# A change to a kernel

A Trainium2 kernel in raw Bass. Each change is traced through the code before it is run; then its result is given, and at the end why.

## The kernel

This version passes the check below. Parts that the changes do not touch are left out, as marked.

~~~python
import itertools
from contextlib import ExitStack
import concourse.bass as bass
import numpy as np
from concourse import mybir
F32 = mybir.dt.float32
F32R = mybir.dt.float32r
BF16 = mybir.dt.bfloat16
ALU = mybir.AluOpType
ACT = mybir.ActivationFunctionType
AX = mybir.AxisListType
P = 128
HI, LO = 0, 1
PASSES = ((HI, HI), (HI, LO), (LO, HI))
D = 512
C = D // P
H = 16
HD = D // H
HG = P // HD
G = H // HG
F = 128
TB = 512
TT = TB // P
# ... lines 24 to 28 left out
FE = 256
UNITS = E + 2
# ... lines 31 to 36 stand in the diff
    return stage[:, n * C * D:(n + 1) * C * D].rearrange("p (c n) -> p c n", c=C)
def x3_slot(stage, n):
    first = UNIT + n % X3_SLOTS * X3_PART
    return stage[:, first:first + X3_PART]
# ... lines 41 to 43 left out
def constants():
    ident = np.eye(P, dtype=np.float32)
    quad = np.arange(P) // HD
    key = np.arange(P) % HD
# ... lines 48 to 67 left out
def decoder_kernel(nc, a, out):
    NB = a["x"].shape[0]
    BLK = a["x"].shape[1] // TB
    NBLK = NB * BLK
    x_blk = a["x"].rearrange("b (k t p) d -> (b k) p t d", t=TT, p=P)
    out_bat = out.rearrange("b (n p) d -> b p n d", p=P)
    x2_dram = nc.dram_tensor("x2_scratch", [NBLK, P, TT * D], F32).ap()
    q_dram = nc.dram_tensor("q_scratch", [NBLK, 2, HD, H * TB], F32).ap()
    x1_dram = nc.dram_tensor("x1_scratch", [NBLK, P, TT * D], F32).ap()
    xq_dram = nc.dram_tensor("xq_scratch", [NBLK, 2, P, C * TB], F32).ap()
    x3_dram = nc.dram_tensor("x3_scratch", [NBLK, P, C * TB], F32).ap()
    with ExitStack() as whole:
        ident = whole.enter_context(nc.sbuf_tensor("ident", [P, P], F32))
        half = whole.enter_context(nc.sbuf_tensor("half", [P, TT], F32))
        stage = whole.enter_context(nc.sbuf_tensor("stage", [P, 3 * C * D], F32))
        with ExitStack() as linear:
            kv_w = linear.enter_context(nc.sbuf_tensor("kv_w", [P, NB, H, HD], F32))
            ks_w = linear.enter_context(nc.sbuf_tensor("ks_w", [P, NB, H, HD], F32))
# ... lines 86 to 93 stand in the diff
    cols = slice(g * HG * TB, (g + 1) * HG * TB)
# ... lines 95 to 101 stand in the diff
    KP_SLOTS, KP_BANKS, BANKS = 6, 4, 3
    MM = C * len(PASSES)
    PARTS = 2
    K3_DMAS, Q_DMAS = 3 * HG, 2 * HG
# ... lines 106 to 122 left out
    def plan(i):
        units = [(key, n) for key in body_jobs(i) for n in range(length(key))]
        steps = []
        for g in range(G):
            part = units[len(units) * g // G:len(units) * (g + 1) // G]
            pieces = []
            for key, group in itertools.groupby(part, lambda unit: unit[0]):
                ns = [n for _, n in group]
                pieces.append((key, ns[0], ns[-1] + 1))
            steps.append(pieces)
# ... lines 133 to 141 stand in the diff
    JOBS += [(1, "KV"), (1, "KS")]
    POS = {key: n for n, key in enumerate(JOBS)}
    ACT_AT, DVE_AT, n_act, n_dve = {}, {}, 0, 0
    for key in JOBS:
        n_act += key[1] in ("T", "Q", "K", "V")
        n_dve += key[1] != "V"
        ACT_AT[key], DVE_AT[key] = n_act, n_dve
    with ExitStack() as ctx:
        def sb(name, shape, dt=F32):
# ... lines 151 to 157 stand in the diff
        v = sb("v", [P, 2, TT, D])
        kp = sb("kp", [P, KP_SLOTS, HG * F])
# ... lines 160 to 167 left out
        pk = [ctx.enter_context(nc.psum_tensor(f"pr_pk{n}", [P, 512], F32)) for n in range(KP_BANKS)]
        p_kv = ctx.enter_context(nc.psum_tensor("pr_p_kv", [P, 512], F32))
        w_in, x_in = [sem(f"w_in{n}") for n in range(3)], sem("x_in")
        q_out, k3_in = [sem(f"q_out{n}") for n in range(PARTS)], [sem(f"k3_in{n}") for n in range(PARTS)]
        f_in, next_in, const_in, const_set = sem("f_in"), sem("next_in"), sem("const_in"), sem("const_set")
        zero_set = sem("zero_set")
        w_hi, w_lo, f_hi, f_lo = sem("w_hi"), sem("w_lo"), sem("f_hi"), sem("f_lo")
        filled, act_read, dve_read = sem("filled"), sem("act_read"), sem("dve_read")
        kp_full, relu_set, e_set, kp_set = sem("kp_full"), sem("relu_set"), sem("e_set"), sem("kp_set")
        stats_set, aggr_set, var_set = sem("stats_set"), sem("aggr_set"), sem("var_set")
        rstd_set, xn_set = sem("rstd_set"), sem("xn_set")
        kv_step, ks_step, kv_taken, sums_set = sem("kv_step"), sem("ks_step"), sem("kv_taken"), sem("sums_set")
# ... lines 180 to 187 stand in the diff
            def _(sp):
                def load_x(m):
                    if m:
                        sp.wait_ge(filled, POS[(m - 1, "T", TT - 1)] + 1)
                    sp.dma_start(x[:], x_blk[m]).then_inc(x_in, 16)
                def queries_out(m, part):
                    sp.wait_ge(dve_read, DVE_AT[(m, "Q", 2 * part + 1)])
                    groups = slice(2 * part, 2 * part + 2)
                    for s in (HI, LO):
                        for j in range(HG):
                            sp.dma_start(q_dram[m, s].rearrange("d (g j t) -> d g j t", g=G, j=HG)[:, groups, j],
                                         kq[j * HD:(j + 1) * HD, s, groups].bitcast(F32)).then_inc(q_out[part], 16)
                def keys_out(m, part):
                    sp.wait_ge(dve_read, DVE_AT[(m, "K", 2 * part + 1)])
                    if m:
                        sp.wait_ge(kp_full, STEPS * (m - 1) + TT * (2 * part + 2))
# ... lines 204 to 210 left out
                sp.dma_start(ident[:], a["ident"]).then_inc(const_in, 16)
                w_src = a["w_qkv"].rearrange("(c p) (n d) -> p c n d", p=P, n=3)
                for n in range(3):
                    sp.dma_start(staged(stage, n), w_src[:, :, n]).then_inc(w_in[n], 16)
                sp.dma_start(kp[0:3 * HD, 0:G].rearrange("p a f -> p (a f)"), a["features3"]).then_inc(f_in, 16)
                load_x(1)
                for i in range(-1, NBLK - 1):
# ... lines 218 to 222 left out
                    if i == 0:
                        sp.wait_ge(w_lo, 3)
                        sp.dma_start(staged(stage, 1), a["w_out"].rearrange("(c p) n -> p c n", p=P)).then_inc(next_in, 16)
# ... lines 226 to 237 stand in the diff
            @block.gpsimd
            def _(pool):
# ... lines 240 to 242 left out
                nc.gpsimd.memset(ks_w[:], 0.0).then_inc(zero_set, 1)
# ... lines 244 to 248 left out
                reciprocal_std(1)
                pool.wait_ge(zero_set, 1)
# ... lines 251 to 257 stand in the diff
                        nc.gpsimd.tensor_tensor(part, part, slot(step), ALU.add).then_inc(ks_step, 1)
                        if n == 2 * TT - 1 and i + 2 < NBLK:
                            reciprocal_std(i + 2)
            @block.scalar
# ... lines 262 to 268 stand in the diff
                    if kind == "T":
                        nc.scalar.copy(xt[:, HI, :, n * P:(n + 1) * P],
                                       bank_of(key)[:].rearrange("p (c n) -> p c n", c=C)).then_inc(act_read, 1)
                    elif kind == "V":
                        if m >= 2:
                            act.wait_ge(kv_step, STEPS * (m - 1))
                        nc.scalar.copy(v[:, m % 2, n], bank_of(key)[:]).then_inc(act_read, 1)
                    else:
                        if kind == "Q" and m:
                            act.wait_ge(k3_in[n // 2], 16 * K3_DMAS * k_before_q(m))
                        if kind == "K" and m < LAST:
                            act.wait_ge(q_out[n // 2], 16 * Q_DMAS * (m + 1))
                        elif kind == "K":
                            act.wait_ge(k3_in[n // 2], 16 * K3_DMAS * m)
                        nc.scalar.copy(kq[:, HI, n], bank_of(key)[:]).then_inc(act_read, 1)
                split_w(0)
                for t in range(TT):
                    take((0, "T", t))
                split_w(1)
# ... lines 288 to 307 stand in the diff
                        for key in jobs[:1]:
                            take(key)
                        for step in steps[2:]:
# ... lines 311 to 322 stand in the diff
                        dve.wait_ge(x_in, 16 * (m + 1))
                    nc.vector.bn_stats(stats[:, t], x[:, t]).then_inc(stats_set, 1)
                def variance(m):
# ... lines 326 to 330 left out
                    nc.vector.tensor_scalar(mv[:, :, 1], mv[:, :, 1], EPS, None, ALU.add).then_inc(var_set, 1)
# ... lines 332 to 335 left out
                def take(key):
                    kind, n = key[1:]
                    dve.wait_ge(act_read, ACT_AT[key])
                    if kind == "T":
                        part = slice(n * P, (n + 1) * P)
                        nc.vector.tensor_tensor(xt[:, LO, :, part], bank_of(key)[:].rearrange("p (c n) -> p c n", c=C),
                                                xt[:, HI, :, part].bitcast(F32), ALU.subtract).then_inc(dve_read, 1)
                    else:
                        nc.vector.tensor_tensor(kq[:, LO, n], bank_of(key)[:], kq[:, HI, n].bitcast(F32),
                                                ALU.subtract).then_inc(dve_read, 1)
                def take_kv(b):
                    dve.wait_ge(kv_step, STEPS * BLK * (b + 1))
                    if b:
                        dve.wait_ge(filled, POS[(b - 1, "KV")] + 1)
                    nc.vector.tensor_copy(kv_sum[:], p_kv[:]).then_inc(kv_taken, 1)
                def kv_out(b):
                    dve.wait_ge(filled, POS[(b, "KV")] + 1)
                    nc.vector.tensor_copy(kv_w[:, b].rearrange("p h d -> p (h d)"), bank_of((b, "KV"))[:])\
                        .then_inc(dve_read, 1)
                def ks_out(b):
                    if b == 0:
                        dve.wait_ge(zero_set, 2)
                    dve.wait_ge(filled, POS[(b, "KS")] + 1)
                    flat = ks_w[:, b].rearrange("p h d -> p (h d)")
                    for j in range(HG):
# ... lines 361 to 370 stand in the diff
                            kv_out(key[0])
                        elif key[1] == "KS":
                            ks_out(key[0])
                        elif key[1] != "V":
# ... lines 375 to 382 left out
                for t in range(TT):
                    take((0, "T", t))
                split_w(1)
                split_w(2)
                dve.wait_ge(f_hi, 1)
# ... lines 388 to 398 stand in the diff
                        take_all(first)
                        for step in steps[2:]:
                            feature(step)
# ... lines 402 to 404 left out
                                norm(i + 2, t)
                        if g == 1 and i + 2 < NBLK:
# ... lines 407 to 414 stand in the diff
            def _(pe):
                def bank_free(key):
                    n = POS[key] - BANKS
                    if n >= 0 and JOBS[n][1] == "V":
                        pe.wait_ge(act_read, ACT_AT[JOBS[n]])
                    elif n >= 0:
                        pe.wait_ge(dve_read, DVE_AT[JOBS[n]])
                def piece(key, lo, hi):
                    kind = key[1]
# ... lines 424 to 427 left out
                    for n in range(lo, hi):
# ... lines 429 to 433 left out
                        elif kind == "KS":
                            if n % HG == 0:
                                pe.wait_ge(ks_step, STEPS * (BLK * (key[0] + 1) - 1) + TT * (n // HG + 1))
                            mm = nc.tensor.matmul(out[:, 2 * n:2 * n + 2], ks_sum[:, key[0], n * F:(n + 1) * F], ones[:],
                                                  start=True, stop=True, skip_group_check=True)
                        else:
                            c, (s, m) = n // 3, PASSES[n % 3]
# ... lines 441 to 450 stand in the diff
                def ready(key):
                    m, kind = key[:2]
                    if kind == "T":
                        pe.wait_ge(xn_set, TT * m + key[2] + 1)
                    elif kind == "KV":
                        pe.wait_ge(kv_taken, m + 1)
                    elif kind != "KS":
                        if kind == ("Q" if m < LAST else "K") and key[2] == 0:
# ... lines 459 to 482 stand in the diff
                    if first and i:
                        pe.wait_ge(kv_taken, i // BLK)
                    for j in range(HG):
                        h = g * HG + j
                        mm = nc.tensor.matmul(p_kv[j * HD:(j + 1) * HD, g * F:(g + 1) * F],
                                              v[:, i % 2, t, h * HD:(h + 1) * HD], slot(step)[:, j * F:(j + 1) * F],
                                              start=first, stop=last, skip_group_check=True)
                    mm.then_inc(kv_step, 1)
                pe.wait_ge(const_in, 16)
# ... lines 492 to 516 stand in the diff
        1: [("XQ", 1, 0, 12)],
        2: [("R", 0), ("R", 1), ("R", 2), ("R", 3), ("XQ", 2, 0, 12)],
# ... lines 519 to 527 left out
    JOBS = []
# ... lines 529 to 534 left out
    POS = {key: n for n, key in enumerate(JOBS)}
    with ExitStack() as ctx:
        def sb(name, shape, dt=F32):
            return ctx.enter_context(nc.sbuf_tensor("li_" + name, shape, dt))
# ... lines 539 to 545 stand in the diff
        bq = sb("bq", [P, C])
        x = sb("x", [P, TT, D])
# ... lines 548 to 554 stand in the diff
        xq = sb("xq", [P, 2, 2, TB], F32R)
# ... lines 556 to 559 left out
        h_bank = [ctx.enter_context(nc.psum_tensor(f"li_h_bank{n}", [P, 512], F32)) for n in range(HBANKS)]
        bank = [ctx.enter_context(nc.psum_tensor(f"li_bank{n}", [P, 512], F32)) for n in range(BANKS)]
# ... lines 562 to 564 left out
        wo_hi, wo_lo, wq_hi, wq_lo = sem("wo_hi"), sem("wo_lo"), sem("wq_hi"), sem("wq_lo")
        x_in, x1_out = sem("x_in"), sem("x1_out")
        xq_out = [sem(f"xq_out{n}") for n in range(2)]
        h_full, bent_set, exp_set, qp_set = sem("h_full"), sem("bent_set"), sem("exp_set"), sem("qp_set")
# ... lines 569 to 571 left out
        num_full, num_taken = sem("num_full"), sem("num_taken")
# ... lines 573 to 578 left out
        TAKEN = {"XQ": xq_taken, "R": r_taken, "O": o_taken, "T": turn_lo}
# ... lines 580 to 596 stand in the diff
                    sp.dma_start(xq_dram[m].rearrange("s p n -> p s n")[:, :, g * TB:(g + 1) * TB],
                                 xq[:, g % 2].bitcast(F32)).then_inc(xq_out[g % 2], 16)
                sp.dma_start(spread_raw.rearrange("p g n -> p (g n)"), a["spread"]).then_inc(const_in, 16)
# ... lines 600 to 607 stand in the diff
                    if i >= 0 and i + 2 < NBLK and s in (2, 4, 6, 7):
                        load_q(i + 2, (2, 4, 6, 7).index(s))
                    if now and s == 6:
                        sp.wait_ge(o_taken, TT * (i + 1))
                        sp.dma_start(x1_dram[i], x[:].rearrange("p t d -> p (t d)")).then_inc(x1_out, 16)
                    if now and s == 7 and i + 1 < NBLK:
                        sp.wait_ge(x1_out, 16 * (i + 1))
                        sp.wait_ge(xn_set, TT * (i + 1))
                        sp.dma_start(x[:], x_blk[i + 1]).then_inc(x_in, 16)
                    if i == 0 and s == 7:
                        sp.wait_ge(wo_lo, 1)
                        sp.wait_ge(wq_lo, 1)
                        for n, name in enumerate(("WkT", "WvT", "WoT")):
                            sp.dma_start(staged(stage, n), a[name].rearrange("(c p) n -> p c n", p=P)).then_inc(next_in, 16)
# ... lines 622 to 627 left out
            def _(pool):
# ... lines 629 to 635 left out
                def reciprocal_low(i, n):
                    cols = slice(n * TB // 2, (n + 1) * TB // 2)
# ... lines 638 to 658 left out
            def _(act):
# ... lines 660 to 672 left out
                def reciprocal_high(i, n):
                    cols = slice(n * TB // 2, (n + 1) * TB // 2)
                    act.wait_ge(recip_set, 2 * i + n + 1)
                    nc.scalar.copy(rec[:, HI, cols], den[:, 1, cols]).then_inc(rec_hi, 1)
                def normalised(i, g):
# ... lines 678 to 680 left out
                    nc.scalar.copy(u_att[:, HI, g], num[:, g]).then_inc(norm_hi, 1)
                def turned(i, t):
# ... lines 683 to 685 left out
                    nc.scalar.copy(u_ln[:, HI, :, t * P:(t + 1) * P],
                                   bank_of(i, "T", t)[:].rearrange("p (c n) -> p c n", c=C)).then_inc(turn_hi, 1)
                def query(m, g):
# ... lines 689 to 692 left out
                    act.wait_ge(xq_full, G * m + g + 1)
# ... lines 694 to 722 stand in the diff
                            take_den(i)
# ... lines 724 to 732 left out
                    if now and s == 2:
                        for g in range(G):
# ... lines 735 to 748 stand in the diff
                        turned(i, 3)
                turns(slot)
            @block.vector
            def _(dve):
                def reciprocal(i, n):
                    cols = slice(n * TB // 2, (n + 1) * TB // 2)
                    dve.wait_ge(den_set, i + 1)
                    nc.vector.reciprocal(den[:, 1, cols], den[:, 0, cols]).then_inc(recip_set, 1)
# ... lines 757 to 760 left out
                def add_out(i, t):
# ... lines 762 to 771 left out
                    nc.vector.tensor_scalar(mv[:, t, 1:2], mv[:, t, 1:2], EPS, None, ALU.add).then_inc(aggr_set, 1)
# ... lines 773 to 779 left out
                def turned(i, t):
                    part = slice(t * P, (t + 1) * P)
# ... lines 782 to 797 stand in the diff
                def query(m, g):
                    dve.wait_ge(xq_hi, G * m + g + 1)
                    nc.vector.scalar_tensor_tensor(xq[:, g % 2, LO], bank_of(m, "XQ", g)[:], bq[:, g:g + 1],
                                                   xq[:, g % 2, HI].bitcast(F32), ALU.add, ALU.subtract)\
                        .then_inc(xq_taken, 1)
                def slot(i, s, ahead, now, behind):
                    first, second = [(lambda h=h: head(i + 1, h)) if ahead else (lambda: None)
# ... lines 805 to 808 left out
                    if s == 1 and now:
# ... lines 810 to 817 stand in the diff
                        normalise(i, 0)
                    first()
# ... lines 820 to 835 left out
                    if s == 2 and now:
# ... lines 837 to 843 stand in the diff
                    if i == 0 and s == 3:
                        dve.wait_ge(wq_hi, 1)
                        nc.vector.tensor_tensor(wq[:, LO], staged(stage, 2), wq[:, HI].bitcast(F32), ALU.subtract)\
# ... lines 847 to 855 left out
            def _(pe):
                def bank_free(key):
                    n = POS[key] - BANKS
                    if n >= 0:
# ... lines 860 to 866 stand in the diff
                        pe.wait_ge(qp_set, n - HBANKS + 1)
# ... lines 868 to 875 stand in the diff
                        mm = nc.tensor.matmul(p_den[j * HD:(j + 1) * HD, :], ks_w[:, b // BLK, HG * g + j], slot_of(j),
                                              start=(g == 0), stop=(g == G - 1), skip_group_check=True)
# ... lines 878 to 883 left out
                    mm.then_inc(num_full, 1)
# ... lines 885 to 925 left out
                def slot(i, s, ahead, now, behind):
                    for h in range(PER * s, PER * (s + 1) if ahead else 0):
                        head(i + 1, h)
                    for job in PLAN[s]:
                        m = block_of(i, job)
                        if m is None:
                            continue
                        {"XQ": queries, "ND": attend_group, "R": spread_out, "O": out_proj, "T": transposes}[job[0]](
                            m, *job[1:])
# ... lines 935 to 941 left out
def attend_cross(nc, a, NB, BLK, x1_dram, xq_dram, x2_dram, x3_dram, ident, half, stage):
    SU = HG + 1
    SLOTS = 2 * SU
    NBLK = NB * BLK
    QRING = 6
    K3 = 3 * HD
    ROWS = K3 + 1
# ... lines 949 to 952 left out
    ahead = lambda i, g: mx(i + 1, g) if i + 1 < NBLK else []
# ... lines 954 to 966 left out
    LAST_JOBS = [(NBLK - 1, kind, n) for kind in ("R", "O", "T") for n in range(G)]
    JOBS = [key for i in range(NBLK) for key in turn_jobs(i, 2, 5)] + LAST_JOBS
    VECTOR_JOBS = [key for i in range(NBLK) for key in turn_jobs(i, 3, MU) if key[1] not in ("T", "MT")] + LAST_JOBS[:-TT]
    POS = {key: n for n, key in enumerate(JOBS)}
    BANKS, SBANKS = 3, 2
# ... lines 972 to 974 left out
    with ExitStack() as ctx:
        def sb(name, shape, dt=F32):
            return ctx.enter_context(nc.sbuf_tensor("cr_" + name, shape, dt))
        def sem(name):
            return ctx.enter_context(nc.semaphore("cr_" + name))
        wo = sb("wo", [P, 2, C, D], F32R)
# ... lines 981 to 990 left out
        q3 = sb("q3", [ROWS, QRING, HG, TB], F32R)
# ... lines 992 to 1007 left out
        bank = [ctx.enter_context(nc.psum_tensor(f"cr_bank{n}", [P, 512], F32)) for n in range(BANKS)]
# ... lines 1009 to 1011 left out
        w_hi, w_lo, const_in, late_in, zero_set = sem("w_hi"), sem("w_lo"), sem("const_in"), sem("late_in"), sem("zero_set")
# ... lines 1013 to 1016 left out
        q_in = [sem(f"q_in{n}") for n in range(QRING)]
        filled, dve_read, act_read, s_full, s_read = (sem("filled"), sem("dve_read"), sem("act_read"), sem("s_full"),
                                                      sem("s_read"))
        heads_used, num_full, num_taken = sem("heads_used"), sem("num_full"), sem("num_taken")
# ... lines 1021 to 1041 left out
                def load_q(i, g):
                    n = G * i + g
                    if n >= QRING:
                        sp.wait_ge(s_full, SU * (n - QRING + 1))
                    src = xq_dram[i].rearrange("s (j d) (g t) -> s d g j t", j=HG, g=G)
                    for r, s in enumerate((HI, LO, HI)):
                        sp.dma_start(q3[r * HD:(r + 1) * HD, n % QRING].bitcast(F32), src[s, :, g]).then_inc(q_in[n % QRING], 16)
# ... lines 1049 to 1149 left out
                def weights(i, g, lo=0, hi=SU):
                    n = G * i + g
                    if n >= 2 and lo == 0:
                        if (n - 2) % G == G - 1:
                            act.wait_ge(num_full, n - 1)
                        else:
                            act.wait_ge(heads_used, (G - 1) * ((n - 2) // G) + (n - 2) % G + 1)
                    for j in range(lo, hi):
                        act.wait_ge(s_full, SU * n + j + 1)
                        nc.scalar.activation(ring[:, SU * (n % 2) + j], s_bank[(SU * n + j) % SBANKS][:], ACT.Exp,
                                             scale=float(HD) ** -0.5).then_inc(s_read, 1)
# ... lines 1161 to 1418 left out
                def slot(i, g, j):
                    return ring[:, SU * ((G * i + g) % 2) + j]
# ... lines 1421 to 1560 left out
def experts(nc, a, NB, BLK, x2_dram, x3_dram, out_bat, ident, stage):
    HALVES = NB * BLK // 2
    STEPS = HALVES * UNITS
# ... lines 1564 to 1566 left out
    TILES = 2 * TT
# ... lines 1568 to 1570 left out
    JOBS = [("LG", 0, 0), ("LG", 0, 1)]
# ... lines 1572 to 1578 left out
    POS = {key: n for n, key in enumerate(JOBS)}
    def done(n, f, j):
        return 2 * MULS * n + MULS * f + j + 1
    with ExitStack() as ctx:
        def sb(name, shape, dt=F32):
            return ctx.enter_context(nc.sbuf_tensor("ex_" + name, shape, dt))
        def sem(name):
            return ctx.enter_context(nc.semaphore("ex_" + name))
# ... lines 1587 to 1619 left out
        sum_set, w_hi, w_lo, wd_hi, wd_lo = sem("sum_set"), sem("w_hi"), sem("w_lo"), sem("wd_hi"), sem("wd_lo")
# ... lines 1621 to 1627 left out
        own, exp_set, share_set = sem("own"), sem("exp_set"), sem("share_set")
# ... lines 1629 to 1762 left out
                def take(n, f, j, dst, taken, read):
                    act.wait_ge(mul, done(n, f, j))
                    if n or f:
                        act.wait_ge(read, FT * n + f)
                    nc.scalar.copy(dst[:], pg[f][BANK[j]][:]).then_inc(taken, 1)
# ... lines 1768 to 1846 left out
                def chain(n, ins):
                    ins.then_inc(own, 1)
                    dve.wait_ge(own, n)
# ... lines 1850 to 1928 left out
                    nc.vector.scalar_tensor_tensor(acc[:, at], bank_of("D", n, i)[:], share[:, NT * half + at, e:e + 1],
                                                   acc[:, at], ALU.mult, ALU.add).then_inc(d_taken, 1)
# ... lines 1931 to 2079 left out
                            mm = nc.tensor.matmul(bank_of("D", n, i)[:], ht[:, s, f, k, t * P:(t + 1) * P],
                                                  wd[:, n % 2, m, f * D:(f + 1) * D], start=(at == 0),
                                                  stop=(at == 3 * FT - 1))
# ... lines 2083 to 2105 left out
    features = np.zeros((P, G, HG, F), np.float32)
# ... lines 2107 to 2138 left out
~~~

## The check

Each version is built for the chip and then run in the instruction-level simulator with its race detector on. The run must end, and the outputs must be finite and agree with the reference within bounds. A version can fail by a data race, a semaphore race, a deadlock, NaN or inf, wrong values, a read of memory that it has not written, or a refusal by the build. The simulator fills memory that was never written with NaN and refuses most reads of bytes that still belong to an earlier tile.

## Change 1, to the kernel above

~~~diff
--- before.py
+++ after.py
@@ -31,6 +31,7 @@
 FT = FE // P
 UNIT = 2 * C * FE + FT * D
 X3_SLOTS = 3
+QSLOTS = 8
 X3_PART = FT * TB
 EPS = 1e-5
 def staged(stage, n):
@@ -86,8 +87,17 @@
             f_w = linear.enter_context(nc.sbuf_tensor("f_w", [3 * HD, H, F], F32R))
             qk3 = linear.enter_context(nc.sbuf_tensor("qk3", [3 * HD, H, TB], F32R))
             q_in = [linear.enter_context(nc.semaphore(f"li_q_in{g}")) for g in range(G)]
-            project(nc, a, NBLK, BLK, x_blk, q_dram, ident, f_w, qk3, q_in, kv_w, ks_w, half, stage)
-            attend_linear(nc, a, NBLK, BLK, x_blk, q_dram, x1_dram, xq_dram, ident, f_w, qk3, q_in, kv_w, ks_w, half, stage)
+            with nc.sbuf_tensor("w_kv", [P, 2, 2, C, D], F32R) as w_kv:
+                pass
+            qp = linear.enter_context(nc.sbuf_tensor("qp", [P, QSLOTS, TB], F32))
+            with nc.sbuf_tensor("qp_rest", [P, H - QSLOTS, TB], F32) as qp_rest:
+                pass
+            wq = linear.enter_context(nc.sbuf_tensor("wq", [P, 2, C, D], F32R))
+            def first_heads(h):
+                return qp[:, h] if h < QSLOTS else qp_rest[:, h - QSLOTS]
+            project(nc, a, NBLK, BLK, x_blk, q_dram, ident, f_w, qk3, q_in, kv_w, ks_w, w_kv, first_heads, half, stage)
+            attend_linear(nc, a, NBLK, BLK, x_blk, q_dram, x1_dram, xq_dram, ident, f_w, qk3, q_in, kv_w, ks_w, qp, first_heads,
+                          wq, half, stage)
         attend_cross(nc, a, NB, BLK, x1_dram, xq_dram, x2_dram, x3_dram, ident, half, stage)
         experts(nc, a, NB, BLK, x2_dram, x3_dram, out_bat, ident, stage)
 def load_group(sp, q_dram, b, g, q3, landed):
@@ -95,7 +105,7 @@
     for r, part in enumerate((HI, LO, HI)):
         sp.dma_start(q3[r * HD:(r + 1) * HD].bitcast(F32).rearrange("p h t -> p (h t)")[:, cols],
                      q_dram[b, part][:, cols]).then_inc(landed, 16)
-def project(nc, a, NBLK, BLK, x_blk, q_dram, ident, f_w, k3, q_in, kv_w, ks_w, half, stage):
+def project(nc, a, NBLK, BLK, x_blk, q_dram, ident, f_w, k3, q_in, kv_w, ks_w, w_kv, first_heads, half, stage):
     NB = NBLK // BLK
     STEPS = G * TT
     LAST = NBLK - 1
@@ -133,9 +143,18 @@
         return steps
     PLANS = {i: plan(i) for i in range(-1, NBLK)}
     def ends(i, g):
-        if i == LAST:
-            return [(LAST, "Q", g - 1)] if g else []
         return [key for key, _, hi in PLANS[i][g] if hi == length(key)]
+    steps_of = lambda i, g: [("F", STEPS * i + TT * g + t) for t in range(TT)]
+    heads_of = lambda g: [("H", HG * g + j) for j in range(HG)]
+    LAST_STEPS = [steps_of(LAST, 0), steps_of(LAST, 1)]
+    for g in range(2):
+        LAST_STEPS.append([key for pair in zip(steps_of(LAST, g + 2), heads_of(g)) for key in pair])
+    LAST_STEPS += [heads_of(2), heads_of(3)]
+    AT = {("F", n): n for n in range(STEPS * LAST)}
+    for key in itertools.chain(*LAST_STEPS):
+        AT[key] = len(AT)
+    def bent_by_vector(key):
+        return key[0] == "H" and key[1] % HG > 0
     JOBS = [(0, "T", t) for t in range(TT)]
     for i in range(-1, NBLK):
         JOBS += body_jobs(i)
@@ -151,7 +170,7 @@
             return ctx.enter_context(nc.sbuf_tensor("pr_" + name, shape, dt))
         def sem(name):
             return ctx.enter_context(nc.semaphore("pr_" + name))
-        w = sb("w", [P, 2, 3, C, D], F32R)
+        w_q = sb("w_q", [P, 2, C, D], F32R)
         x = sb("x", [P, TT, D])
         xt = sb("xt", [P, 2, C, TB], F32R)
         kq = sb("kq", [P, 2, C, TB], F32R)
@@ -180,8 +199,14 @@
         def bank_of(key):
             return pj[POS[key] % BANKS]
         k_before_q = lambda m: m if m < LAST else m + 1
+        def weights(s, n):
+            return w_kv[:, s, n - 1] if n else w_q[:, s]
         def slot(n):
             return kp[:, n % KP_SLOTS]
+        def made(key):
+            return slot(key[1]) if key[0] == "F" else first_heads(key[1])
+        def pk_of(key):
+            return pk[AT[key] % KP_BANKS]
         f_raw = kp[0:3 * HD, 0:G].rearrange("p a (j f) -> p (a j) f", f=F)
         with nc.Block() as block:
             @block.sync
@@ -226,12 +251,24 @@
                         sp.dma_start(staged(stage, 2), a["WqT"].rearrange("(c p) n -> p c n", p=P)).then_inc(next_in, 16)
                     if m + 2 < NBLK:
                         load_x(m + 2)
-                for part in range(PARTS):
-                    for g in (2 * part, 2 * part + 1):
-                        sp.wait_ge(q_out[part], 16 * Q_DMAS)
-                        sp.wait_ge(kp_full, STEPS * LAST + TT * (g + 1))
-                        load_group(sp, q_dram, 0, g, k3, q_in[g])
-                    queries_out(LAST, part)
+                def first_queries(g):
+                    sp.wait_ge(q_out[g // 2], 16 * Q_DMAS)
+                    sp.wait_ge(kp_full, AT[steps_of(LAST, g)[-1]] + 1)
+                    load_group(sp, q_dram, 0, g, k3, q_in[g])
+                def second_queries(g):
+                    sp.wait_ge(q_out[g // 2], 16 * Q_DMAS * 2)
+                    sp.wait_ge(kp_full, AT[heads_of(g)[-1]] + 1)
+                    load_group(sp, q_dram, 1, g, k3, q_in[g])
+                first_queries(0)
+                first_queries(1)
+                first_queries(2)
+                second_queries(0)
+                first_queries(3)
+                queries_out(LAST, 0)
+                second_queries(1)
+                second_queries(2)
+                second_queries(3)
+                queries_out(LAST, 1)
                 for part in range(PARTS):
                     sp.wait_ge(q_out[part], 16 * Q_DMAS * NBLK)
                 sp.wait_ge(next_in, 32)
@@ -251,7 +288,7 @@
                 for i in range(NBLK):
                     for n in range(STEPS):
                         step = STEPS * i + n
-                        pool.wait_ge(kp_set, step + 1)
+                        pool.wait_ge(kp_set, AT[("F", step)] + 1)
                         if n // TT == 0 and step >= STEPS or n % TT:
                             pool.wait_ge(ks_step, step)
                         part = ks_sum[:, i // BLK, n // TT * HG * F:(n // TT + 1) * HG * F]
@@ -262,7 +299,7 @@
             def _(act):
                 def split_w(n):
                     act.wait_ge(w_in[n], 16)
-                    nc.scalar.copy(w[:, HI, n], staged(stage, n)).then_inc(w_hi, 1)
+                    nc.scalar.copy(weights(HI, n), staged(stage, n)).then_inc(w_hi, 1)
                 def take(key):
                     m, kind, n = key
                     act.wait_ge(filled, POS[key] + 1)
@@ -288,20 +325,26 @@
                 split_w(2)
                 act.wait_ge(f_in, 16)
                 nc.scalar.copy(f_w[:], f_raw).then_inc(f_hi, 1)
-                def feature(step):
-                    if step >= KP_SLOTS:
+                def feature(key):
+                    at, step = AT[key], key[1]
+                    if key[0] == "F" and step >= KP_SLOTS:
                         act.wait_ge(kv_step, step - KP_SLOTS + 1)
                         act.wait_ge(ks_step, step - KP_SLOTS + 1)
-                    elif step == 0:
+                    elif key == ("F", 0):
                         act.wait_ge(f_lo, 1)
-                    act.wait_ge(kp_full, step + 1)
-                    nc.scalar.activation(slot(step), pk[step % KP_BANKS][:], ACT.Relu, scale=-1.0)\
-                        .then_inc(relu_set, 1)
-                    act.wait_ge(relu_set, step + 1)
-                    nc.scalar.activation(slot(step), slot(step), ACT.Exp, scale=-1.0).then_inc(e_set, 1)
-                for i in range(-1, NBLK):
+                    if bent_by_vector(key):
+                        act.wait_ge(relu_set, at + 1)
+                        nc.scalar.activation(made(key), made(key), ACT.Exp).then_inc(e_set, 1)
+                        return
+                    act.wait_ge(kp_full, at + 1)
+                    if at:
+                        act.wait_ge(relu_set, at)
+                    nc.scalar.activation(made(key), pk_of(key)[:], ACT.Relu, scale=-1.0).then_inc(relu_set, 1)
+                    act.wait_ge(relu_set, at + 1)
+                    nc.scalar.activation(made(key), made(key), ACT.Exp, scale=-1.0).then_inc(e_set, 1)
+                for i in range(-1, LAST):
                     for g in range(G):
-                        steps = [STEPS * i + n for n in range(TT * g, TT * g + TT)] if i >= 0 else []
+                        steps = steps_of(i, g) if i >= 0 else []
                         jobs = [key for key in ends(i, g) if key[1] in ("T", "Q", "K", "V")]
                         for step in steps[:2]:
                             feature(step)
@@ -311,12 +354,18 @@
                             feature(step)
                         for key in jobs[1:]:
                             take(key)
-                take((LAST, "Q", G - 1))
+                for n, steps in enumerate(LAST_STEPS):
+                    for step in steps[:2]:
+                        feature(step)
+                    if n >= 2:
+                        take((LAST, "Q", n - 2))
+                    for step in steps[2:]:
+                        feature(step)
             @block.vector
             def _(dve):
                 def split_w(n):
                     dve.wait_ge(w_hi, n + 1)
-                    nc.vector.tensor_tensor(w[:, LO, n], staged(stage, n), w[:, HI, n].bitcast(F32),
+                    nc.vector.tensor_tensor(weights(LO, n), staged(stage, n), weights(HI, n).bitcast(F32),
                                             ALU.subtract).then_inc(w_lo, 1)
                 def tile_stats(m, t):
                     if t == 0:
@@ -361,10 +410,21 @@
                         last = nc.vector.tensor_copy(flat[:, j * HD:(H - HG + j) * HD + G:HG * HD + 1],
                                                      bank_of((b, "KS"))[:, 2 * j:2 * (H - HG + j) + 1:2 * HG])
                         last.then_inc(*((dve_read, 1) if j == HG - 1 else (sums_set, 1)))
-                def feature(step):
-                    dve.wait_ge(e_set, step + 1)
-                    nc.vector.scalar_tensor_tensor(slot(step), pk[step % KP_BANKS][:], 0.0, slot(step),
-                                                   ALU.max, ALU.add).then_inc(kp_set, 1)
+                def bend(key):
+                    dve.wait_ge(kp_full, AT[key] + 1)
+                    dve.wait_ge(relu_set, AT[key])
+                    if key == heads_of(0)[1]:
+                        dve.wait_ge(filled, POS[(LAST, "V", TT - 1)] + 1)
+                    nc.vector.tensor_scalar(made(key), pk_of(key)[:], 0.0, None, ALU.min).then_inc(relu_set, 1)
+                def feature(key):
+                    dve.wait_ge(e_set, AT[key] + 1)
+                    nc.vector.scalar_tensor_tensor(made(key), pk_of(key)[:], 0.0, made(key), ALU.max, ALU.add)\
+                        .then_inc(kp_set, 1)
+                def last_features(steps, following):
+                    for key, after in zip(steps, following):
+                        if after and bent_by_vector(after):
+                            bend(after)
+                        feature(key)
                 def take_all(keys):
                     for key in keys:
                         if key[1] == "KV":
@@ -388,11 +448,11 @@
                 low_rows = slice(2 * HD, 3 * HD)
                 nc.vector.tensor_tensor(f_w[low_rows], f_raw[low_rows], f_w[low_rows].bitcast(F32), ALU.subtract)\
                     .then_inc(f_lo, 1)
-                for i in range(-1, NBLK):
+                for i in range(-1, LAST):
                     if i == KV_BODY:
                         take_kv(0)
                     for g in range(G):
-                        steps = [STEPS * i + n for n in range(TT * g, TT * g + TT)] if i >= 0 else []
+                        steps = steps_of(i, g) if i >= 0 else []
                         first, jobs = ends(i, g)[:1], ends(i, g)[1:]
                         for step in steps[:2]:
                             feature(step)
@@ -407,8 +467,16 @@
                             for t in range(TT):
                                 tile_stats(i + 2, t)
                             variance(i + 2)
-                take((LAST, "Q", G - 1))
-                take_kv(1)
+                flat = list(itertools.chain(*LAST_STEPS)) + [None]
+                for n, steps in enumerate(LAST_STEPS):
+                    first = AT[steps[0]] - AT[flat[0]]
+                    following = flat[first + 1:first + 1 + len(steps)]
+                    last_features(steps[:2], following[:2])
+                    if n >= 2:
+                        take((LAST, "Q", n - 2))
+                    last_features(steps[2:], following[2:])
+                    if n == 4:
+                        take_kv(1)
                 kv_out(1)
                 ks_out(1)
             @block.tensor
@@ -441,10 +509,10 @@
                             g = key[2]
                             cols = slice(g * P, (g + 1) * P)
                             if kind == "V":
-                                mm = nc.tensor.matmul(out[:], xt[:, s, c, cols], w[:, m, 2, c], start=(n == 0),
+                                mm = nc.tensor.matmul(out[:], xt[:, s, c, cols], weights(m, 2)[:, c], start=(n == 0),
                                                       stop=(n == MM - 1))
                             else:
-                                mm = nc.tensor.matmul(out[:], w[:, s, "QK".index(kind), c, cols], xt[:, m, c],
+                                mm = nc.tensor.matmul(out[:], weights(s, "QK".index(kind))[:, c, cols], xt[:, m, c],
                                                       start=(n == 0), stop=(n == MM - 1))
                     if hi == length(key):
                         mm.then_inc(filled, 1)
@@ -459,24 +527,31 @@
                             pe.wait_ge(dve_read, DVE_AT[(m, "T", TT - 1)])
                         if m == 0 and key[2] == 0:
                             pe.wait_ge(w_lo, "QKV".index(kind) + 1)
+                def pk_free(key):
+                    if AT[key] >= KP_BANKS:
+                        pe.wait_ge(kp_set, AT[key] - KP_BANKS + 1)
                 def features(i, n):
                     g, t = n // TT, n % TT
-                    step = STEPS * i + n
+                    key = ("F", STEPS * i + n)
                     if t == 0 and g % 2 == 0:
                         pe.wait_ge(k3_in[g // 2], 16 * K3_DMAS * (i + 1))
-                    if step == 0:
+                    if key[1] == 0:
                         pe.wait_ge(f_lo, 1)
-                    if step >= KP_BANKS:
-                        pe.wait_ge(kp_set, step - KP_BANKS + 1)
+                    pk_free(key)
                     for j in range(HG):
-                        mm = nc.tensor.matmul(pk[step % KP_BANKS][:, j * F:(j + 1) * F],
-                                              k3[:, g * HG + j, t * P:(t + 1) * P], f_w[:, g * HG + j], start=True,
-                                              stop=True, skip_group_check=True)
+                        mm = nc.tensor.matmul(pk_of(key)[:, j * F:(j + 1) * F], k3[:, g * HG + j, t * P:(t + 1) * P],
+                                              f_w[:, g * HG + j], start=True, stop=True, skip_group_check=True)
                     mm.then_inc(kp_full, 1)
+                def head(h):
+                    key = ("H", h)
+                    if h % HG == 0:
+                        pe.wait_ge(q_in[h // HG], 48)
+                    pk_free(key)
+                    nc.tensor.matmul(pk_of(key)[:], f_w[:, h], k3[:, h], start=True, stop=True).then_inc(kp_full, 1)
                 def kv(i, n):
                     g, t = n // TT, n % TT
                     step = STEPS * i + n
-                    pe.wait_ge(kp_set, step + 1)
+                    pe.wait_ge(kp_set, AT[("F", step)] + 1)
                     if g == 0:
                         pe.wait_ge(act_read, ACT_AT[(i, "V", t)])
                     first, last = i % BLK == 0 and n == 0, i % BLK == BLK - 1 and t == TT - 1
@@ -492,25 +567,31 @@
                 pe.wait_ge(const_set, 2)
                 for t in range(TT):
                     piece((0, "T", t), 0, TT)
-                for i in range(-1, NBLK):
+                for i in range(-1, LAST):
                     for g in range(G):
-                        if 0 <= i < LAST or i == LAST and g == 0:
-                            for t in range(TT):
-                                features(i, TT * g + t)
-                        for key, lo, hi in PLANS[i][g] if i < LAST else []:
+                        for t in range(TT if i >= 0 else 0):
+                            features(i, TT * g + t)
+                        for key, lo, hi in PLANS[i][g]:
                             piece(key, lo, hi)
                         for t in range(TT if i >= 0 else 0):
                             kv(i, TT * g + t)
-                            if i == LAST:
-                                if g + 1 < G:
-                                    features(i, TT * (g + 1) + t)
-                                piece((LAST, "Q", g), MM // TT * t, MM // TT * (t + 1))
-                                if g + 1 == G and t:
-                                    piece((1, "KS"), HG * (t - 1), HG * t)
+                for t in range(TT):
+                    features(LAST, t)
+                for g in range(G):
+                    for t in range(TT):
+                        kv(LAST, TT * g + t)
+                        if g + 1 < G:
+                            features(LAST, TT * (g + 1) + t)
+                        piece((LAST, "Q", g), MM // TT * t, MM // TT * (t + 1))
+                        if g:
+                            head(HG * (g - 1) + t)
+                for t in range(TT):
+                    head(HG * (G - 1) + t)
+                    piece((1, "KS"), HG * t, HG * (t + 1))
                 piece((1, "KV"), 0, length((1, "KV")))
-                piece((1, "KS"), HG * (G - 1), HG * G)
-def attend_linear(nc, a, NBLK, BLK, x_blk, q_dram, x1_dram, xq_dram, ident, f_w, q3, q_in, kv_w, ks_w, half, stage):
-    SLOTS, PER, QSLOTS, HBANKS, BANKS = 8, 2, 8, 3, 3
+def attend_linear(nc, a, NBLK, BLK, x_blk, q_dram, x1_dram, xq_dram, ident, f_w, q3, q_in, kv_w, ks_w, qp, first_heads, wq,
+                  half, stage):
+    SLOTS, PER, HBANKS, BANKS = 8, 2, 3, 3
     MM = C * len(PASSES)
     PLAN = {
         0: [("ND", 3), ("XQ", 0, 0, 12)],
@@ -539,7 +620,6 @@
         def sem(name):
             return ctx.enter_context(nc.semaphore("li_" + name))
         wo = sb("wo", [P, 2, C, D], F32R)
-        wq = sb("wq", [P, 2, C, D], F32R)
         spread = sb("spread", [P, G, P], F32R)
         rec = sb("rec", [P, 2, TB], F32R)
         bias = sb("bias", [P, D])
@@ -548,7 +628,6 @@
         u_att = sb("u_att", [P, 2, C, TB], F32R)
         u_ln = sb("u_ln", [P, 2, C, TB], F32R)
         xn = sb("xn", [P, 2, D])
-        qp = sb("qp", [P, QSLOTS, TB])
         num = sb("num", [P, G, TB])
         den = sb("den", [P, 2, TB])
         tiny = sb("tiny", [P, 1])
@@ -580,17 +659,17 @@
         spread_raw = den[:, 0].rearrange("p (g n) -> p g n", g=G)
         def bank_of(i, kind, n):
             return bank[POS[(i, kind, n)] % BANKS]
-        def bent_by_vector(n):
-            return n < H and n % 2 == 1
+        def slot_free(engine, n):
+            engine.wait_ge(num_full, n // HG + 1 if n < QSLOTS else (n + H - QSLOTS) // HG + 1)
         def turns(slot):
             for i in range(-1, NBLK + 1):
                 for s in range(SLOTS):
-                    slot(i, s, 0 <= i + 1 < NBLK, 0 <= i < NBLK, 0 <= i - 1 < NBLK)
+                    slot(i, s, 0 < i + 1 < NBLK, 0 <= i < NBLK, 0 <= i - 1 < NBLK)
         with nc.Block() as block:
             @block.sync
             def _(sp):
                 def load_q(b, g):
-                    sp.wait_ge(h_full, H * (b - 1) + HG * (g + 1))
+                    sp.wait_ge(h_full, H * (b - 2) + HG * (g + 1))
                     load_group(sp, q_dram, b, g, q3, q_in[g])
                 def query_out(m, g):
                     sp.wait_ge(xq_taken, G * m + g + 1)
@@ -600,8 +679,6 @@
                 sp.dma_start(bq[:], a["bqT"]).then_inc(const_in, 16)
                 sp.dma_start(bias[:], a["b_out"].broadcast_to([P, D])).then_inc(const_in, 16)
                 sp.dma_start(x[:], x_blk[0]).then_inc(x_in, 16)
-                for g in range(G):
-                    load_q(1, g)
                 def slot(i, s, ahead, now, behind):
                     if behind and s in (1, 2, 3, 7):
                         query_out(i - 1, (1, 2, 3, 7).index(s))
@@ -694,29 +771,23 @@
                     nc.scalar.activation(xq[:, g % 2, HI], bank_of(m, "XQ", g)[:], ACT.Identity, bias=bq[:, g:g + 1])\
                         .then_inc(xq_hi, 1)
                 def slot(i, s, ahead, now, behind):
+                    if i == -1 and s == 0:
+                        nc.scalar.copy(wo[:, HI], staged(stage, 1)).then_inc(wo_hi, 1)
                     for h in range(PER * s, PER * (s + 1) if ahead else 0):
-                        n = H * (i + 1) + h
+                        n = H * i + h
                         if now and s == 0 and h == 1:
                             take_den(i)
                         if now and s == 1 and h == PER + 1:
                             reciprocal_high(i, 1)
-                        if n >= QSLOTS:
-                            act.wait_ge(num_full, (n - QSLOTS) // HG + 1)
-                        if bent_by_vector(n):
-                            act.wait_ge(bent_set, n + 1)
-                            nc.scalar.activation(qp[:, n % QSLOTS], qp[:, n % QSLOTS], ACT.Exp).then_inc(exp_set, 1)
-                            continue
+                        slot_free(act, n)
                         act.wait_ge(h_full, n + 1)
-                        if n and bent_by_vector(n - 1):
-                            act.wait_ge(bent_set, n)
                         nc.scalar.activation(qp[:, n % QSLOTS], h_bank[n % HBANKS][:], ACT.Relu, scale=-1.0)\
                             .then_inc(bent_set, 1)
                         act.wait_ge(bent_set, n + 1)
                         nc.scalar.activation(qp[:, n % QSLOTS], qp[:, n % QSLOTS], ACT.Exp, scale=-1.0)\
                             .then_inc(exp_set, 1)
-                    if i == -1 and s == 2:
-                        nc.scalar.copy(wo[:, HI], staged(stage, 1)).then_inc(wo_hi, 1)
                     if i == 0 and s == 3:
+                        act.wait_ge(num_full, G)
                         nc.scalar.copy(wq[:, HI], staged(stage, 2)).then_inc(wq_hi, 1)
                     if now and s == 0:
                         if not ahead:
@@ -735,14 +806,14 @@
                             normalised(i, g)
                     if behind and s == 2:
                         query(i - 1, 2)
-                    if ahead and s in (3, 5):
+                    if (ahead or i == -1) and s in (3, 5):
                         take_num(i + 1, (s - 3) // 2)
                     if behind and s == 6:
                         query(i - 1, 3)
                     if now and s == 6:
                         turned(i, 0)
                         turned(i, 1)
-                    if ahead and s == 7:
+                    if (ahead or i == -1) and s == 7:
                         take_num(i + 1, 2)
                     if now and s == 7:
                         turned(i, 2)
@@ -782,16 +853,8 @@
                     dve.wait_ge(turn_hi, TT * i + t + 1)
                     nc.vector.tensor_tensor(u_ln[:, LO, :, part], bank_of(i, "T", t)[:].rearrange("p (c n) -> p c n", c=C),
                                             u_ln[:, HI, :, part].bitcast(F32), ALU.subtract).then_inc(turn_lo, 1)
-                def bend(n):
-                    if n >= QSLOTS:
-                        dve.wait_ge(num_full, (n - QSLOTS) // HG + 1)
-                    dve.wait_ge(h_full, n + 1)
-                    if n:
-                        dve.wait_ge(bent_set, n)
-                    nc.vector.tensor_scalar(qp[:, n % QSLOTS], h_bank[n % HBANKS][:], 0.0, None, ALU.min)\
-                        .then_inc(bent_set, 1)
                 def head(i, h):
-                    n = H * i + h
+                    n = H * (i - 1) + h
                     dve.wait_ge(exp_set, n + 1)
                     nc.vector.scalar_tensor_tensor(qp[:, n % QSLOTS], h_bank[n % HBANKS][:], 0.0, qp[:, n % QSLOTS],
                                                    ALU.max, ALU.add).then_inc(qp_set, 1)
@@ -810,8 +873,6 @@
                         reciprocal(i, 1)
                     if s == 6 and now:
                         add_out(i, 3)
-                    if i == -1:
-                        bend(PER * s + 1)
                     if s == 2 and behind:
                         query(i - 1, 1)
                     if s == 2 and now:
@@ -837,7 +898,7 @@
                         normalise(i, 3)
                     if s == 6 and now:
                         norm(i, 3)
-                    if i == -1 and s == 4:
+                    if i == -1 and s == 0:
                         dve.wait_ge(wo_hi, 1)
                         nc.vector.tensor_tensor(wo[:, LO], staged(stage, 1), wo[:, HI].bitcast(F32), ALU.subtract)\
                             .then_inc(wo_lo, 1)
@@ -860,7 +921,7 @@
                         m, kind, index = JOBS[n]
                         pe.wait_ge(TAKEN[kind], 4 * m + index + 1)
                 def head(b, h):
-                    n = H * b + h
+                    n = H * (b - 1) + h
                     if h % HG == 0:
                         pe.wait_ge(q_in[h // HG], 48 * (b + 1))
                     if n >= HBANKS:
@@ -868,8 +929,9 @@
                     nc.tensor.matmul(h_bank[n % HBANKS][:], f_w[:, h], q3[:, h], start=True, stop=True).then_inc(h_full, 1)
                 def attend_group(b, g):
                     n = G * b + g
-                    pe.wait_ge(qp_set, H * b + HG * (g + 1))
-                    slot_of = lambda j: qp[:, (HG * n + j) % QSLOTS]
+                    if b:
+                        pe.wait_ge(qp_set, H * (b - 1) + HG * (g + 1))
+                    slot_of = lambda j: qp[:, (HG * n + j) % QSLOTS] if b else first_heads(HG * g + j)
                     if g == 0 and b:
                         pe.wait_ge(den_set, b)
                     for j in range(HG):
~~~

### Trace

1. The hunks, in order.
 - QSLOTS becomes a module constant, 8.
 - decoder_kernel: `w_kv` [P,2,2,C,D] is freed at once; `qp` (8 slots), `qp_rest` (8 slots, freed) and `wq` follow; `first_heads` is new.
 - project: `LAST_STEPS`, `AT`, `bent_by_vector`; `w` is split into `w_q` and `w_kv`; `weights`, `made`, `pk_of`.
 - SP tail: `first_queries` and `second_queries` on q_in, q_out, kp_full.
 - Pool: kp_set wait through AT.
 - ACT and DVE: features keyed F/H, relu_set shared, `bend`, new last phase, `take_kv(1)` moved.
 - PE: `pk_free`, `head`, new last-block loop, KS and KV pieces at the end.
 - attend_linear: block 0 heads removed, head numbers shifted by H, `slot_free`, wo split moved to slot 0, num_full wait before wq.

2. Space. `w_kv` is 2*2*4*512*4 = 32768 bytes per partition. `qp` is 8*512*4 = 16384, and `qp_rest` and `wq` are 16384 each at the same place. So `w_kv` covers exactly `qp` plus `wq`. The old `w` was 49152; now `w_q` 16384 plus 32768 is the same. attend_linear loses `wq` and `qp` locally and holds them outside. No growth.

3. Does a head overwrite K/V weights still in use? H0 writes `qp[:, 0]`, the HI half of `w_kv`. ACT waits `kp_full` AT+1 and has already taken every V tile of LAST through `filled`. H1 is written by DVE, which waits `filled, POS[(LAST, "V", TT - 1)] + 1`. PE matmuls complete in program order, as the Trainium skill's TensorE page says, and the head matmuls follow all V pieces. Closed.

4. AT against PE order, counted from the last block. AT: F0..F7 = 0..7, then F8,H0,F9,H1,... to F15,H7 = 8..23, H8..H15 = 24..31. PE: `features(LAST, t)` gives F0..3. g=0 gives F4..7; g=1 gives F(8+t),H(t); g=2 gives F(12+t),H(4+t); g=3 gives H8..11; the tail gives H12..15. They agree, so kp_full and kp_set counts name the right key.

5. Can PE and DVE lock over `bend`? Before feature F9 (AT 10), DVE bends H1 (AT 11), needing kp_full. PE's H1 needs kp_set >= 8; DVE has set 10. Middle: H5 (AT 19) needs 16, with 18 set. H9 (AT 25) needs 22, with 24 set; kv before it needs AT[F13]+1 = 19. H13 stands behind `piece((1, "KS"), 0, 4)`, whose bank needs Q2 read; DVE takes Q2 at n=4, before that bend. No cycle.

6. relu_set with two writers. ACT waits `relu_set, at` before its own Relu, DVE waits `relu_set, AT[key]` before its min, and each Exp waits at+1. The increments are strictly chained. Bent heads compute exp(min(x,0)); the others exp(-relu(-x)). Equal; the DVE add then uses max(x,0). Closed.

7. Query loads. SP order is first 0,1,2, second 0, first 3. H12 needs first 3, which stands behind second 0, needing H3 (PE g=1) and F15 (g=2): both earlier. `second_queries(0)` wants q_out[0] at 2*16*Q_DMAS before `queries_out(LAST, 0)` is issued. That holds if block 1 is not LAST; NBLK is set by input shapes not printed. The `m >= 2` branch and the separate KV for batch 0 and 1 over BLK blocks each fit NBLK = 4. PE's 48 in project and `48 * (b + 1)` = 96 for b=1 match the load counts.

8. The end of the PE stream. JOBS ends in `[(1, "KV"), (1, "KS")]`, so with Q3 at position q, KV is q+1 and KS is q+2. A piece ends in `if hi == length(key): mm.then_inc(filled, 1)`. Which of the two increments first?
 Before: KS pieces 0..12 in the loop, then KV whole, then KS 12..16. KV raised filled to q+2, KS to q+3.
 Now: `for t in range(TT): head(...)`, `piece((1, "KS"), HG * t, HG * (t + 1))` runs 0..4, 4..8, 8..12, 12..16, and only then `piece((1, "KV"), 0, length((1, "KV")))`.
 The definition of length is left out, but the passing code had to raise filled for KS at hi = HG*G = 16, since `ks_out` waits POS+1 = q+3. So length is 16 and the new t=3 piece raises filled to q+2.

9. Who waits on q+2? `kv_out(1)` has `dve.wait_ge(filled, POS[(b, "KV")] + 1)`, i.e. q+2, then copies `bank_of((b, "KV"))` into `kv_w[:, 1]`. The KS increment meets that wait, while the KV matmuls into `pj[(q+1) % 3]` stand later in the PE queue. Does another wait order them? Before `kv_out(1)` DVE waited e_set and kp_full for heads up to H15, act_read for Q3, and kv_step in `take_kv(1)`. All their PE increments precede the KV piece. PE's `kv_taken` wait orders only DVE's `kv_sum` copy before KV. So nothing orders PE's write of that bank before DVE's read.

10. Could timing hide it? After H15 DVE still awaits ACT's Relu and Exp, so PE may finish KV before the copy. Even then the wait only guarantees KS. With the copy early, it reads Q1's old product or meets the writes in the same bank and quadrants. Both increments come from PE in program order, so the count itself is not ambiguous; the memory access is. `ks_out(1)` waits q+3 and is sound, since KS is then complete.

11. attend_linear. Block 1 heads n=0..7 overwrite `qp`; `slot_free` waits num_full n//4+1, the block 0 group that used the slot. n=8 waits (8+8)//4+1 = 5, group 0 of block 1. Correct. `wq` overlays heads 8..15; ACT waits `num_full, G`, and ND 3 of block 0 is in slot 0 of i=0, before slot 3. DVE follows through wq_hi. `load_q(2, g)` waits h_full HG*(g+1), block 1's heads. wo is split from stage 1, which project awaited through `next_in, 32`. Closed.

12. Weighing. The overlays, the AT numbering and the query reloads hold as far as printed. The one fault is the swapped completion order of KS and KV: `kv_out(1)` reads a PSUM bank that nothing orders after PE's writes. The missing order exists on every schedule; stale values arise only on some. The forecast is a data race on the KV bank, met at the end of project, with a small chance that timing hides it.

Verdict before the run: it fails with a data race (chance of passing: 10 in 100).

### Result

The version failed with a data race.

~~~text
PsumBankConflict: PSUM bank conflict (core 0): DVE READ(pr_pj1) and the earlier PE WRITE(pr_pj1) both use PSUM bank 1, partitions 0-31, and nothing orders them: the earlier instruction is PE instruction #2360 and engine DVE is only synchronized with PE instructions through #2356.
Prior Instruction I-5728 :  PE Matmult out=[dt.float32@pr_pj1_set+384:[[512, 128], [1, 128]]] in=[dt.float32@ident_set:[[128, 128], [1, 128]], dt.float32@pr_kv_sum_set+384:[[512, 128], [1, 128]]] start_tensor_calc=True stop_tensor_calc=True is_transpose=True tile_size=(128, 128) tile_position=(0, 0)  update:S[pr_filled]++1
Current Instruction I-2855 : DVE TensorCopy wait:S[pr_filled]>=131 out=[dt.float32@kv_w_set+512:[[1024, 128], [1, 512]]] in=[dt.float32@pr_pj1_set:[[512, 128], [1, 512]]]  update:S[pr_dve_read]++1
~~~

## Why change 1 failed

Another version passed the same check. Against the failing version:

~~~diff
--- before.py
+++ after.py
@@ -158,7 +158,7 @@
     JOBS = [(0, "T", t) for t in range(TT)]
     for i in range(-1, NBLK):
         JOBS += body_jobs(i)
-    JOBS += [(1, "KV"), (1, "KS")]
+    JOBS += [(1, "KS"), (1, "KV")]
     POS = {key: n for n, key in enumerate(JOBS)}
     ACT_AT, DVE_AT, n_act, n_dve = {}, {}, 0, 0
     for key in JOBS:
@@ -477,8 +477,8 @@
                     last_features(steps[2:], following[2:])
                     if n == 4:
                         take_kv(1)
+                ks_out(1)
                 kv_out(1)
-                ks_out(1)
             @block.tensor
             def _(pe):
                 def bank_free(key):
~~~

PE raises `pr_filled` in the order its code issues the pieces. Change 1 issues the last `piece((1, "KS"), HG * t, HG * (t + 1))` before `piece((1, "KV"), 0, length((1, "KV")))`. `JOBS += [(1, "KV"), (1, "KS")]` still numbers KV first. The message gives `wait:S[pr_filled]>=131`, so KV has POS 130 and bank 130 % 3 = 1, and KS has POS 131.

KS finishing therefore raises `pr_filled` to 131, and KV finishing raises it to 132. `kv_out(1)` waits for 131, which KS meets, then reads pr_pj1. The checker has DVE synchronized through PE #2356, likely the last KS matmul. The write at `pr_pj1_set+384`, #2360, is likely the fourth and last KV transpose. The deciding rule, from code and message: a count on a shared semaphore proves only as many completions as PE has made, in PE's order.

Hunk 1 gives KS 130 and KV 131, so `ks_out(1)` waits for 131 and `kv_out(1)` for 132, each its own piece. That is a cure. Hunk 2 puts DVE's copies in the same order, which fits DVE_AT; hunk 1 alone already corrects both waits (not run).

A chip is exposed too: the copy may take old bytes, or meet the write in one bank and quadrant, which the Trainium skill's PSUM page describes as a hardware error with wrong data.

The trace in hindsight. The forecast was right. Steps 8 and 9 decided it: KS raises `filled` to q+2, the value `kv_out(1)` awaits, and the message bears this out with q = 129.
Step 7 is false in "each fit NBLK = 4": KV at POS 130, with 16 T, Q, K and V jobs per block plus KV and KS of batch 0, gives 8 blocks. This was a guess; its conclusion that block 1 is not LAST stands.
Step 10 is false in "DVE still awaits ACT's Relu and Exp": for H15, 15 % 4 = 3, so DVE bends it itself and awaits only ACT's Exp.
Step 8 inferred the left-out `length`; the result supports it. Step 11 placed ND 3 by the left-out `block_of`.
The message calls the PE write earlier and still objects, so the timing doubt of step 10 is settled for the checker.

To carry over. When a change reorders pieces that raise one shared semaphore, and waits are computed from a job list, compare the order of the final increments on the producing engine with that list, down to the tail.
